# A change to a kernel

A Trainium2 kernel in raw Bass. Each change is traced through the code before it is run; then its result is given, and at the end why.

## The inputs

From the reference program:

~~~python
kernel_name = 'mk_flamingo_gated_d2_seqx_r4_c130c2'
~~~

The reference program's inputs, by name, type and shape:

~~~text
x: float32 [2, 512, 256]
ctx_1024: float32 [2, 1024, 256]
fside_1x1xSxS2_0: float32 [1, 1, 512, 1024]
mask_BxSxS2_bf1: bool [2, 512, 1024]
g_xattn: float32 [2]
g_ffn: float32 [2]
L0_xattn_wq: float32 [256, 256]
L0_xattn_bq: float32 [256]
L0_xattn_wk: float32 [256, 256]
L0_xattn_bk: float32 [256]
L0_xattn_wv: float32 [256, 256]
L0_xattn_bv: float32 [256]
L0_xattn_wo: float32 [256, 256]
L0_xattn_bo: float32 [256]
L0_ffn_ternary_weight: int32 [256, 256]
L0_ffn_bias: float32 [256]
L0_ffn_act_scale: float32 []
L1_xattn_Wq: float32 [1024, 256]
L1_xattn_Wk: float32 [1024, 256]
L1_xattn_Wv: float32 [1024, 256]
L1_xattn_Wp: float32 [256, 1024]
L1_ffn_gate_w: float32 [1024, 256]
L1_ffn_up_w: float32 [1024, 256]
L1_ffn_down_w: float32 [256, 1024]
L1_ffn_s_in: float32 [1]
L1_ffn_s_in_down: float32 [1]
~~~

## The kernel

This version passes the check below. Parts that the changes do not touch are left out, as marked.

~~~python
from contextlib import ExitStack
import concourse.bass as bass
from concourse import mybir
ALU = mybir.AluOpType
ACT = mybir.ActivationFunctionType
AX = mybir.AxisListType
F32 = mybir.dt.float32
F32R = mybir.dt.float32r
BF16 = mybir.dt.bfloat16
FP8 = mybir.dt.float8e4
U8 = mybir.dt.uint8
U32 = mybir.dt.uint32
I32 = mybir.dt.int32
RMAX = bass.bass_isa.ReduceOp.max
P = 128
B, SQ, SK, D = 2, 512, 1024, 256
DC = D // P
NQT = B * SQ // P
NKT = B * SK // P
QT = SQ // P
KC = SK // P
UT = 4
FF = 1024
BLK = 16
SLICE = 512
NSL = 3 * D * FF // (P * SLICE)
SLICE_STEPS = 14
EPS = 1e-5
MASKED = -(2.0 ** 100)
ROUND = 1.5 * 2.0 ** 23
GRID = 1.5 * 2.0 ** 22
QB = 127.0
FP4_MAX, FP8_MAX = 6.0, 448.0
ACC_E4 = 128.0
MIN_E4 = 2.0 ** -9
class Layer:
    def __init__(self, name, groups, heads, qscale, bias, passes):
        self.name, self.groups, self.heads = name, groups, heads
        self.width = w = P // heads
        self.qscale, self.bias, self.passes = qscale, bias, passes
        self.qtiles = UT // heads
        self.qw = self.qtiles * P
        self.units = QT // self.qtiles
        self.tiles = QT * heads
        self.phases = B * groups
        if passes == 2:
            self.q_slots = [(0, 0), (1, w)]
            self.k_slots = [(0, 0, 0), (0, w, 0), (1, 0, 1), (1, w, 1)]
        else:
            self.q_slots = [(0, 0), (0, w), (1, 2 * w), (1, 3 * w)]
            self.k_slots = [(0, 0, 0), (1, w, 0), (0, 2 * w, 0), (1, 3 * w, 0)]
        self.stack_dmas = heads * (len(self.q_slots) + 2 * len(self.k_slots))
        kinds = "first mid last end".split()
        self.steps = {kind: self.plan(kind) for kind in kinds}
        self.order = {kind: [x for after in self.steps[kind] for x in after if x[0] != "PV"]
                      for kind in kinds}
        self.by_dve = self.units
        self.by_act = len(self.order["mid"]) - self.units
    def plan(self, kind):
        if kind == "end":
            return [[("PV", -1, j) for j in range(UT)] + [("Y", -2), ("R", -1)], [("Y", -1)]]
        steps = []
        for t in range(self.tiles):
            u, j = t // UT, t % UT
            after = []
            if j == UT - 1 and self.exists(u - 2, kind):
                after.append(("Y", u - 2))
            if self.exists(u - 1, kind):
                after.append(("PV", u - 1, j))
            if kind != "last":
                v = UT if self.units == 2 else UT + 1
                after += {0: [("K", 0)], 1: [("K", 1)], 2: [("Q", 0)],
                          v: [("V", 0)], self.units * 2 + 1: [("V", 1)]}.get(t, [])
            if j == UT - 1 and self.exists(u - 1, kind):
                after.append(("R", u - 1))
            steps.append(after)
        return steps
    def exists(self, u, kind):
        return u >= 0 or kind != "first"
    def unit(self, g, b, u):
        return (g, b, u) if u >= 0 else (g if b else g - 1, 1 - b, self.units + u)
    def used(self, phase, what=None, kind="mid"):
        n = 0 if what is None else self.order[kind].index(what) + 1
        return 5 + phase * (self.by_act + self.by_dve) - 3 * (kind != "first") - 5 * (kind == "end") + n
    def taken(self, phase, what=None, kind="mid"):
        n = 0 if what is None else sum(x[0] != "Y" for x in self.order[kind][:self.order[kind].index(what) + 1])
        return 5 + phase * self.by_act - (kind != "first") - 5 * (kind == "end") + n
    def given(self, phase, kind="mid"):
        return 1 + phase * self.by_dve - 2 * (kind != "first")
    def projected(self, phase, what):
        if is_static(phase, 0):
            return PROJECTIONS.index(what) + 1
        return self.taken(phase - 1, what, "first" if is_static(phase, 1) else "mid")
    def run(self, eng, phase):
        phase(0, 0, "first")
        phase(0, 1, "mid")
        with eng.Fori(1, self.groups - 1) as g:
            phase(g, 0, "mid")
            phase(g, 1, "mid")
        phase(self.groups - 1, 0, "mid")
        phase(self.groups - 1, 1, "last")
        phase(self.groups, 0, "end")
def is_static(v, n):
    return isinstance(v, int) and v == n
PROJECTIONS = [("K", 0), ("K", 1), ("Q", 0), ("V", 0), ("V", 1)]
L0 = Layer("l0", 4, 4, 0.25, True, 1)
L1 = Layer("l1", 8, 2, 0.0625, False, 2)
def build(nc, x, ctx, fside, mask, gates, w_l0, wo_l0, b_qk, b_v, b_o, w_tern, b_ffn, act_scale,
          w_l1, wo_l1, w_ff, s_in, s_in_down, ident, out):
    ident_in = ident
    with ExitStack() as st:
        def sb(name, shape, dt=F32):
            return st.enter_context(nc.sbuf_tensor(name, shape, dt))
        sems = {}
        def sem(name):
            sems[name] = st.enter_context(nc.semaphore(name))
            return sems[name]
# ... lines 118 to 144 left out
        def ab(name, shape, dt=F32):
            return big.enter_context(nc.sbuf_tensor(name, shape, dt))
# ... lines 147 to 151 left out
        with nc.sbuf_tensor("stage", [P, 6144], F32) as stage:
            pass
        k_stack = ab("k_stack", [P, B, 4, SK], F32R)
        q_stack = ab("q_stack", [P, B, 4, SQ], F32R)
        raw = ab("raw", [P, 3, SQ])
        halves = ab("halves", [P, 2, 3 * SQ], F32R)
        v_sb = ab("v_sb", [P, B, KC, P])
        attn = ab("attn", [P, B, SQ])
        w_in = ab("w_in", [P, 3, DC, P])
        w_out = ab("w_out", [P, D])
        diag = ab("diag", [P, UT * P])
        rsum = ab("rsum", [P, 2 * P])
        den = ab("den", [P, 2, UT])
        rec = ab("rec", [P, 2, UT])
# ... lines 166 to 178 left out
        def pt_tile(L, t, half):
            j = t % UT
            pt = probsT[:, (t // UT) % 2, :].rearrange("p (c h q) -> p c h q", c=KC, h=L.heads)
            at = (j // L.heads) * P
            return pt[:, half * 4:half * 4 + 4, j % L.heads, at:at + P]
        ff = ExitStack()
        def fb(name, shape, dt=F32):
            return ff.enter_context(nc.sbuf_tensor(name, shape, dt))
# ... lines 187 to 201 left out
        ps = [st.enter_context(nc.psum_tensor(n, s, F32)) for n, s in (
            ("ps_s", [P, 2, SK]), ("ps_t", [P, 2, 512]), ("ps_o", [P, 512]), ("ps_j", [P, 512]))]
        ps_s, ps_t, ps_o, ps_j = ps
# ... lines 205 to 207 left out
        G = {n: st.enter_context(nc.semaphore("s_" + n)) for n in names}
        S = {L.name: {n: st.enter_context(nc.semaphore(f"{L.name}_{n}")) for n in (
# ... lines 210 to 227 left out
        def turn_taken(k):
            if k < FF_W:
                return (G["turn_d"], k // 2 + 1) if k % 2 == 0 else (G["turn_a"], k // 2 + 1)
            return G["turn_a"], FF_W // 2 + k - FF_W + 1
        @block.sync
        def _(sp):
            sp.dma_start(ident[:, :], ident_in).then_inc(G["const"], 16)
            sp.dma_start(ctx_raw, ctx.rearrange("b (t p) d -> p (b t) d", p=P)).then_inc(G["ctx"], 16)
            sp.dma_start(x_sb[:, :, :], x.rearrange("b (t p) d -> p (b t) d", p=P)).then_inc(G["x"], 16)
            def weights(L, dst, src, g, what):
                sp.dma_start(dst[:, :], src[bass.ds(g, 1), :, :].rearrange("a p n -> (a p) n")
                             ).then_inc(S[L.name][what], 16)
            weights(L0, w_in, w_l0, 0, "w")
            weights(L0, w_out, wo_l0, 0, "wo")
            sp.dma_start(mask_u8, mask.rearrange("b (t p) k -> p (b t) k", p=P)).then_inc(G["mask"], 16)
            for dst, src in ((tg[:, :], gates.partition_broadcast(P)),
                             (bqk_sb[:, :, :], b_qk), (bv_sb[:, :], b_v),
                             (bo_sb[:, :], b_o.partition_broadcast(P)),
                             (bf_sb[:, :], b_ffn.partition_broadcast(P)),
                             (sc[:, 0:1], act_scale.partition_broadcast(P)),
                             (sc[:, 1:2], s_in.partition_broadcast(P)),
                             (sc[:, 2:3], s_in_down.partition_broadcast(P)),
                             (tern, w_tern.rearrange("(c p) o -> p c o", p=P))):
                sp.dma_start(dst, src).then_inc(G["small"], 16)
            for half in range(2):
                if half:
                    sp.wait_ge(G["wabs"], 1)
                sp.dma_start(w_abs_in, w_ff[:, half * NSL // 2:(half + 1) * NSL // 2, :]
                             ).then_inc(G["wraw"], 16)
            def load_slice(i):
                sp.wait_ge(G["wfp4"], SLICE_STEPS * i + 8)
                sp.dma_start(w_slice[:, :], w_ff[:, bass.ds(i, 1), :].rearrange("p a n -> p (a n)")
                             ).then_inc(G["wslice"], 16)
            def stack(L, b, nxt):
                s, w = S[L.name], L.width
                if not is_static(nxt, 0):
                    sp.wait_ge(s["scores"], L.tiles * (nxt - 1) + 1)
                for part in range(2):
                    cols = slice(part * 512, (part + 1) * 512)
                    sp.wait_ge(s["split"], 3 * nxt + part + 1)
                    for h in range(L.heads):
                        for half, row, k in L.k_slots:
                            sp.dma_start(k_stack[row:row + w, b, h * L.passes + k, cols].bitcast(F32),
                                         halves[h * w:h * w + w, half, cols].bitcast(F32)
                                         ).then_inc(s["stack"], 16)
                sp.wait_ge(s["split"], 3 * nxt + 3)
                for h in range(L.heads):
                    for half, row in L.q_slots:
                        sp.dma_start(q_stack[row:row + w, b, h, :].bitcast(F32),
                                     halves[h * w:h * w + w, half, SK:].bitcast(F32)
                                     ).then_inc(s["stack"], 16)
            def attention(L, src, src_out):
                s = S[L.name]
                def pair(g, slices=False):
                    if slices:
                        load_slice(2 * g - 2)
                    stack(L, 1, 2 * g + 1)
                    if slices:
                        load_slice(2 * g - 1)
                    if not is_static(g, L.groups - 1):
                        kind = "first" if is_static(g, 0) else "mid"
                        sp.wait_ge(s["use"], L.used(2 * g, ("V", 1), kind))
                        weights(L, w_in, src, g + 1, "w")
                    if not is_static(g, 0):
                        sp.wait_ge(s["use"], L.used(2 * g, ("Y", -1)))
                        weights(L, w_out, src_out, g, "wo")
                    if not is_static(g, L.groups - 1):
                        stack(L, 0, 2 * g + 2)
                stack(L, 0, 0)
                if L is L0:
                    sp.wait_ge(G["mb0"], QT)
                    sp.wait_ge(G["mb1"], QT)
                pair(0)
                with sp.Fori(1, L.groups - 1) as g:
                    pair(g, L is L1)
                pair(L.groups - 1)
            attention(L0, w_l0, wo_l0)
            sp.wait_ge(S["l0"]["max"], L0.tiles * L0.phases)
            sp.dma_start(bias_sb[:, :, :], fside.rearrange("a b (t p) k -> p (a b t) k", p=P)
                         ).then_inc(G["fside"], 16)
            sp.wait_ge(S["l0"]["out_d"], L0.by_dve * L0.phases + 1)
            weights(L1, w_in, w_l1, 0, "w")
            weights(L1, w_out, wo_l1, 0, "wo")
            attention(L1, w_l1, wo_l1)
            o = out.rearrange("b (t p) d -> p (b t) d", p=P)
            for i in range(NQT):
                sp.wait_ge(G["final"], i + 1)
                sp.dma_start(o[:, i, :], x_sb[:, i, :]).then_inc(G["out"], 16)
            sp.wait_ge(G["out"], 16 * NQT)
        @block.gpsimd
        def _(pool):
            pool.memset(ones[:, :], 1.0).then_inc(G["ones"], 1)
            pool.wait_ge(G["const"], 16)
            pool.tensor_copy(ident_bf[:, :], ident[:, :]).then_inc(G["identbf"], 1)
            def split(L, nxt, c):
                s = S[L.name]
                cols = slice(c * SQ, (c + 1) * SQ)
                if not is_static(nxt, 0):
                    pool.wait_ge(s["stack"], 16 * L.stack_dmas * nxt)
                pool.wait_ge(s["out_a"], L.projected(nxt, PROJECTIONS[c]))
                pool.tensor_tensor(halves[:, 1, cols], raw[:, c, :], halves[:, 0, cols].bitcast(F32),
                                   ALU.subtract).then_inc(s["split"], 1)
            def spread(L, ph, u, kind):
                s = S[L.name]
                pool.wait_ge(s["rec"], ph * L.units + u + 2)
                if L.exists(u - 1, kind):
                    pool.wait_ge(s["use"], L.used(ph, ("R", u - 1), kind))
                pool.tensor_tensor(
                    diag[:, :].rearrange("p (t n) -> p t n", n=P),
                    ident[:, :].unsqueeze(1).to_broadcast([P, UT, P]),
                    rec[:, u % 2, :].unsqueeze(2).to_broadcast([P, UT, P]), ALU.mult).then_inc(s["diag"], 1)
            def attention(L):
                s = S[L.name]
                pool.sem_inc(s["diag"], 2)
                for c in range(3):
                    split(L, 0, c)
                if L is L0:
                    pool.wait_ge(G["mask"], 16)
                    for t in range(QT, 2 * QT):
                        pool.tensor_scalar(mask_bias[:, t, :], mask_u8[:, t, :], -MASKED, MASKED,
                                           ALU.mult, ALU.add).then_inc(G["mb1"], 1)
                def phase(g, b, kind):
                    ph = 2 * g + b
                    if kind in ("first", "mid"):
                        for c in range(3):
                            split(L, ph + 1, c)
                    if kind != "end":
                        for u in range(L.units):
                            spread(L, ph, u, kind)
                L.run(pool, phase)
# ... lines 358 to 362 left out
        def _(pe):
            def turn(first, n, pieces, dt, wait):
                for i in range(n):
                    k = first + i
# ... lines 367 to 372 left out
                    for q, piece in enumerate(pieces(i)):
                        mm = pe.transpose(bank[:, q * P:(q + 1) * P], piece,
                                          (ident_bf if dt is BF16 else ident)[:, :])
                    mm.then_inc(G["turn"], 1)
            def rows_first(src, per):
                return lambda i: [src[:, 4 * (i % per) + q, (i // per) * P:(i // per + 1) * P]
                                  for q in range(4)]
            def project(L, what, b):
                kind, part = what
                for i in range(4 if kind == "V" else 1):
                    for c in range(DC):
                        if kind == "V":
                            at = b * SK + (part * 4 + i) * P
                            mm = pe.matmul(ps_j[:, i * P:(i + 1) * P], ctxT[:, c, at:at + P],
                                           w_in[:, 2, c, :], start=(c == 0), stop=(c == DC - 1))
                        elif kind == "K":
                            at = b * SK + part * 512
                            mm = pe.matmul(ps_j[:, :], w_in[:, 1, c, :], ctxT[:, c, at:at + 512],
                                           start=(c == 0), stop=(c == DC - 1))
                        else:
                            mm = pe.matmul(ps_j[:, :], w_in[:, 0, c, :],
                                           xnT[:, c, b * SQ:(b + 1) * SQ],
                                           start=(c == 0), stop=(c == DC - 1))
                mm.then_inc(S[L.name]["use"], 1)
            def scores(L, b, t, n):
                s = S[L.name]
                h, qc = t % L.heads, t // L.heads
                if n is not None:
                    pe.wait_ge(s["max"], n - 1)
                for half in range(2):
                    for k in range(L.passes):
                        mm = pe.matmul(ps_s[:, t % 2, half * 512:(half + 1) * 512],
                                       q_stack[:, b, h, qc * P:(qc + 1) * P],
                                       k_stack[:, b, h * L.passes + k, half * 512:(half + 1) * 512],
                                       start=(k == 0), stop=(k == L.passes - 1))
                mm.then_inc(s["scores"], 1)
            def values(L, g, b, u, part):
                s, w, ph = S[L.name], L.width, 2 * g + b
                k = ph * L.units + u
                _, b, own = L.unit(g, b, u)
                if part == 0:
                    pe.wait_ge(s["copied_d"], UT * (k + 1) + 1)
                    pe.wait_ge(s["copied_a"], UT * (k + 1) + 1)
                    pe.wait_ge(s["attn"], k + 1)
                    pe.wait_ge(s["out_a"], L.projected(ph if u >= 0 else ph - 1, ("V", 1)))
                at = (own % 2) * 256
                pt = probsT[:, own % 2, :].rearrange("p (c h q) -> p c h q", c=KC, h=L.heads)
                for c in range(part * KC // UT, (part + 1) * KC // UT):
                    for h in range(L.heads):
                        mm = pe.matmul(ps_o[h * w:(h + 1) * w, at:at + L.qw],
                                       v_sb[:, b, c, h * w:(h + 1) * w], pt[:, c, h, :],
                                       start=(c == 0), stop=(c == KC - 1), skip_group_check=True)
                if part == UT - 1:
                    mm.then_inc(s["pv"], 1)
            def attention(L):
                s = S[L.name]
                pe.sem_inc(s["turned"], 8)
                pe.sem_inc(s["pv"], 2)
                pe.sem_inc(s["scores"], 1)
                pe.wait_ge(s["w"], 16)
                for i, what in enumerate(PROJECTIONS):
                    if i:
                        pe.wait_ge(s["out_a"], i)
                    project(L, what, 0)
                pe.wait_ge(s["stack"], 16 * L.stack_dmas)
                scores(L, 0, 0, None)
                scores(L, 0, 1, None)
                scores(L, 0, 2, 2)
                def phase(g, b, kind):
                    ph = 2 * g + b
                    by_act, by_dve = L.taken(ph, None, kind), L.given(ph, kind)
                    for t, after in enumerate(L.steps[kind]):
                        n = ph * L.tiles + t
                        if kind != "end":
                            if t + 3 < L.tiles:
                                scores(L, b, t + 3, n + 3)
                            elif kind != "last":
                                if t + 3 == L.tiles:
                                    pe.wait_ge(s["stack"], 16 * L.stack_dmas * (ph + 2))
                                scores(L, 1 - b, t + 3 - L.tiles, n + 3)
                            pe.wait_ge(s["probs"], n + 1)
                            for half in range(2):
                                pe.wait_ge(s["copied_a" if half else "copied_d"], n + 1)
                                for c in range(4):
                                    at = (half * 4 + c) * P
                                    mm = pe.transpose(ps_t[:, half, c * P:(c + 1) * P],
                                                      probs[:, t % 4, at:at + P], ident[:, :])
                                mm.then_inc(s["turned"], 1)
                        for what in after:
                            what_kind, u = what[0], what[1]
                            if what_kind == "PV":
                                values(L, g, b, u, what[2])
                                continue
                            group, batch, own = L.unit(g, b, u)
                            if what_kind == "R":
                                pe.wait_ge(s["diag"], ph * L.units + u + 3)
                            elif what_kind == "Y":
                                pe.wait_ge(s["attn"], ph * L.units + u + 2)
                                pe.wait_ge(s["wo"], 16 * (group + 1))
                            elif what == ("K", 0):
                                pe.wait_ge(s["w"], 16 * (g + b + 1))
                            pe.wait_ge(s["out_a"], by_act)
                            pe.wait_ge(s["out_d"], by_dve)
                            if what_kind == "R":
                                w = L.width
                                for h in range(L.heads):
                                    mm = pe.matmul(ps_j[h * w:(h + 1) * w, 0:L.qw], ones[:, 0:w],
                                                   diag[:, h * L.qw:(h + 1) * L.qw],
                                                   start=True, stop=True, skip_group_check=True)
                                mm.then_inc(s["use"], 1)
                            elif what_kind == "Y":
                                for i in range(L.qtiles):
                                    at = own * L.qw + i * P
                                    mm = pe.matmul(ps_j[:, i * D:(i + 1) * D], attn[:, batch, at:at + P],
                                                   w_out[:, :], start=True, stop=True)
                                mm.then_inc(s["use"], 1)
                            else:
                                project(L, what, 1 - b)
                            if what_kind == "Y":
                                by_dve += 1
                            else:
                                by_act += 1
                L.run(pe, phase)
# ... lines 496 to 507 left out
            for i in range(NQT):
                if i >= 2:
                    pe.wait_ge(G["y0_out"], i - 1)
                for c in range(DC):
                    mm = pe.matmul(ps_s[:, i % 2, 0:D], x_intT[:, c, i * P:(i + 1) * P], w_ffn0[:, c, :],
                                   start=(c == 0), stop=(c == DC - 1))
                mm.then_inc(G["y0"], 1)
            turn(L1_X, 4, rows_first(xn, 2), F32, lambda i: pe.wait_ge(G["xn"], 2 * NQT + 4 * (i % 2) + 4))
            pe.wait_ge(*turn_taken(FF_W - 2))
# ... lines 517 to 522 left out
            def weight_pieces(i):
                m, j = i // 4, i % 4
                if m < 2:
                    return [w_in_rows[:, 8 * m + 4 * (j % 2) + q, (j // 2) * P:(j // 2 + 1) * P] for q in range(4)]
                return [w_ff_rows[:, q % 2, (2 * j + q // 2) * P:(2 * j + q // 2 + 1) * P] for q in range(4)]
            pe.wait_ge(S["l1"]["out_d"], L1.by_dve * L1.phases + 1)
            turn(FF_W, 12, weight_pieces, BF16, lambda i: pe.wait_ge(G["wfp4"], SLICE_STEPS * (NSL + 1)))
            def up(i):
                for j in range(2):
                    if i:
                        pe.wait_ge(G["hid" if j else "silu"], i)
                    for half in range(2):
                        for c in range(DC):
                            mm = pe.matmul(ps_s[:, j, half * 512:(half + 1) * 512],
                                           xqT[:, c, i * P:(i + 1) * P],
                                           guT[:, j, c, half * 512:(half + 1) * 512],
                                           start=(c == 0), stop=(c == DC - 1))
                    mm.then_inc(G["up"], 1)
            def down(i):
                pe.wait_ge(G["quant"], 3 + i)
# ... lines 543 to 545 left out
                for c in range(FF // P):
                    mm = pe.transpose(bank[:, c * P:(c + 1) * P], by_ff[:, i % 2, c * P:(c + 1) * P],
                                      ident_bf[:, :])
                mm.then_inc(G["turn"], 1)
                pe.wait_ge(G["hT"], i + 1)
                if i:
                    pe.wait_ge(G["final"], i)
                for c in range(FF // P):
                    mm = pe.matmul(ps_o[:, 0:D], hT[:, i % 2, c, :], dnT[:, c, :],
                                   start=(c == 0), stop=(c == FF // P - 1))
                mm.then_inc(G["down"], 1)
            def turn_x(half):
                turn(FF_X + 2 * half, 2, lambda c: [by_in[:, 4 * half + q, c * P:(c + 1) * P] for q in range(4)],
                     BF16, lambda c: pe.wait_ge(G["quant"], half + 1))
                pe.wait_ge(*turn_taken(FF_X + 2 * half + 1))
# ... lines 561 to 568 left out
        def _(act):
            def turn_out(first, n, dst):
                for i in range(n):
                    k = first + i
                    if turn_taken(k)[0] is G["turn_a"]:
                        act.wait_ge(G["turn"], k + 1)
                        o, bank = dst(i, ps_t[:, k % 2, :])
                        act.activation(o, bank, ACT.Copy).then_inc(G["turn_a"], 1)
            def attention(L):
                s = S[L.name]
                def exp(t, n, unit, wait):
                    act.wait_ge(s["max"], n + 1)
                    if wait:
                        act.wait_ge(s["rec"], unit)
                    j = t % UT
                    j = (j % L.heads) * L.qtiles + j // L.heads
                    act.activation(probs[:, t % 4, :], probs[:, t % 4, :], ACT.Exp, scale=-1.0,
                                   bias=negmax[:, t % 4:t % 4 + 1],
                                   accum_out=den[:, (t // UT) % 2, j:j + 1]).then_inc(s["probs"], 1)
                def take(what, g, b, nxt):
                    kind, part = what
                    if kind == "V":
                        if not is_static(nxt, 0):
                            act.wait_ge(s["pv"], 2 + L.units * (nxt - 1))
                        act.activation(v_sb[:, b, 4 * part:4 * part + 4, :],
                                       ps_j[:, :].rearrange("p (c n) -> p c n", n=P),
                                       ACT.Copy).then_inc(s["out_a"], 1)
                    else:
                        c = PROJECTIONS.index(what)
                        if not is_static(nxt, 0):
                            act.wait_ge(s["split"], 3 * (nxt - 1) + c + 1)
                            act.wait_ge(s["stack"], 16 * L.stack_dmas * nxt)
                        act.nop(nofuse=True)
                        bias = bqk_sb[:, 0 if kind == "Q" else 1, bass.ds(g, 1)] if L.bias else 0.0
                        scale = L.qscale if kind == "Q" else 1.0
                        act.activation(halves[:, 0, c * SQ:(c + 1) * SQ], ps_j[:, :], ACT.Identity,
                                       bias=bias, scale=scale)
                        act.activation(raw[:, c, :], ps_j[:, :], ACT.Identity, bias=bias,
                                       scale=scale).then_inc(s["out_a"], 1)
                act.sem_inc(s["copied_a"], 1)
                for i, what in enumerate(PROJECTIONS):
                    act.wait_ge(s["use"], i + 1)
                    take(what, 0, 0, 0)
                exp(0, 0, 0, False)
                exp(1, 1, 0, False)
                def take_sums(k, use):
                    act.wait_ge(s["use"], use)
                    act.wait_ge(s["attn"], k + 1)
                    act.activation(rsum[:, 0:L.qw], ps_j[:, 0:L.qw], ACT.Copy).then_inc(s["out_a"], 1)
                def phase(g, b, kind):
                    ph = 2 * g + b
                    if kind == "end":
                        take_sums(ph * L.units - 2, L.used(ph, None, kind))
                        take_sums(ph * L.units - 1, L.used(ph, ("R", -1), kind))
                        return
                    for t in range(L.tiles):
                        n = ph * L.tiles + t
                        if t + 2 < L.tiles:
                            exp(t + 2, n + 2, ph * L.units + (t + 2) // UT, (t + 2) % UT == 0)
                        elif kind != "last":
                            exp(t + 2 - L.tiles, n + 2, (ph + 1) * L.units, t + 2 == L.tiles)
                        if t == 0 and kind != "first":
                            take_sums(ph * L.units - 2, L.used(ph, None, kind))
                        for what in L.steps[kind][t - 1] if t else []:
                            if what[0] == "R":
                                take_sums(ph * L.units + what[1], L.used(ph, what, kind))
                            elif what[0] in ("K", "Q", "V"):
                                act.wait_ge(s["use"], L.used(ph, what, kind))
                                take(what, g + b, 1 - b, ph + 1)
                        act.wait_ge(s["turned"], 8 + 2 * n + 2)
                        act.wait_ge(s["pv"], ph * L.units + t // UT + 1)
                        act.activation(pt_tile(L, t, 1), ps_t[:, 1, :].rearrange("p (c q) -> p c q", q=P),
                                       ACT.Copy).then_inc(s["copied_a"], 1)
                L.run(act, phase)
            def layernorm():
                act.wait_ge(G["var"], ln[0] + 1)
                act.activation(rstd[:, 1, :], rstd[:, 0, :], ACT.Sqrt).then_inc(G["sd"], 1)
                ln[0] += 1
# ... lines 647 to 661 left out
            def weight_out(i, bank):
                m, j = i // 4, i % 4
                bank = bank.bitcast(BF16)[:, 0:512]
                if m < 2:
                    return guT[:, m, j // 2, (j % 2) * 512:(j % 2 + 1) * 512], bank
                return dnT[:, 2 * j:2 * j + 2, :].rearrange("p c n -> p (c n)"), bank
            turn_out(FF_W, 12, weight_out)
            def silu(i):
                act.wait_ge(G["up"], 2 * i + 1)
                if i >= 2:
                    act.wait_ge(G["hid"], i - 1)
                act.activation(sig[:, i % 2, :], ps_s[:, 0, :], ACT.Silu,
                               scale=gsc[:, 3, 0:1]).then_inc(G["silu"], 1)
# ... lines 675 to 688 left out
        def _(dve):
            count = [0]
            def then(ins):
                count[0] += 1
                ins.then_inc(G["dve"], 1)
                dve.wait_ge(G["dve"], count[0])
            def turn_out(first, n, dst):
                for i in range(n):
                    k = first + i
                    if turn_taken(k)[0] is G["turn_d"]:
                        dve.wait_ge(G["turn"], k + 1)
                        o, bank = dst(i, ps_t[:, k % 2, :])
                        dve.tensor_copy(o, bank).then_inc(G["turn_d"], 1)
# ... lines 702 to 738 left out
            def quantise(i, step):
# ... lines 740 to 749 left out
                def blocks(v):
                    return v.rearrange("p (b e) -> p b e", e=BLK)
                def spread(v):
                    return v.unsqueeze(2).to_broadcast([P, SLICE // BLK, BLK])
                if step == 0:
                    ins = dve.tensor_reduce(r[0], blocks(w_slice[:, :]), AX.X, ALU.max,
                                            apply_absolute_value=True)
                elif step == 1:
                    ins = dve.tensor_scalar(r[1], r[0], scales6[:, bass.ds(i, 1)], FP8_MAX, ALU.mult, ALU.min)
                elif step == 2:
                    dve.tensor_scalar(lo, r[1], ACC_E4, None, ALU.min, saturate=False)
                    ins = dve.tensor_scalar(hi, r[1], ACC_E4, 0.5, ALU.max, ALU.mult, saturate=False)
                elif step == 3:
                    ins = dve.scalar_tensor_tensor(out=r[2], in0=hi, scalar=2.0, in1=lo,
                                                   op0=ALU.mult, op1=ALU.add)
                elif step == 4:
                    dve.tensor_scalar(r[3], r[2], -ACC_E4, None, ALU.add)
                    ins = dve.tensor_scalar(r[4], r[2], -ACC_E4, MIN_E4, ALU.add, ALU.max)
                elif step == 5:
                    ins = dve.reciprocal(r[5], r[4])
                elif step == 6:
                    ins = dve.tensor_scalar(r[5], r[5], scales_up[:, bass.ds(i, 1)], None, ALU.mult)
                elif step == 7:
                    ins = dve.tensor_tensor(blocks(a), blocks(w_slice[:, :]), spread(r[5]), ALU.mult)
                elif step == 8:
                    ins = dve.tensor_scalar(m.bitcast(U32), a.bitcast(U32), 0x7F800000, None, ALU.bitwise_and)
                elif step == 9:
                    ins = dve.tensor_scalar(m, m, 1.0, None, ALU.max)
                elif step == 10:
                    ins = dve.scalar_tensor_tensor(out=t, in0=m, scalar=GRID, in1=a, op0=ALU.mult, op1=ALU.add)
                elif step == 11:
                    ins = dve.scalar_tensor_tensor(out=t, in0=m, scalar=-GRID, in1=t, op0=ALU.mult, op1=ALU.add)
                elif step == 12:
                    ins = dve.tensor_scalar(t, t, FP4_MAX, -FP4_MAX, ALU.min, ALU.max)
                else:
                    ins = dve.tensor_tensor(blocks(w_fp4[:, bass.ds(i, 1), :].rearrange("p a n -> p (a n)")),
                                            blocks(t), spread(r[3]), ALU.mult)
                ins.then_inc(G["wfp4"], 1)
            def attention(L, gate):
                s = S[L.name]
                for name in ("rec", "copied_d", "attn", "out_d"):
                    dve.sem_inc(s[name], 1)
                def maxima(b, t, n):
                    dve.wait_ge(s["scores"], n + 2)
                    dve.wait_ge(s["turned"], 8 + 2 * (n - 3))
                    dve.nop(nofuse=True)
                    qc = t // L.heads
                    bias = mask_bias[:, b * QT + qc, :] if L is L0 else bias_sb[:, qc, :]
                    dve.tensor_tensor_reduce(out=probs[:, t % 4, :], in0=ps_s[:, t % 2, :], in1=bias,
                                             scale=-1.0, scalar=3.0e38, op0=ALU.add, op1=ALU.min,
                                             accum_out=negmax[:, t % 4:t % 4 + 1]).then_inc(s["max"], 1)
                def sums(ph, u, n):
                    dve.wait_ge(s["probs"], n + 1)
                    dve.wait_ge(s["diag"], ph * L.units + u + 1)
                    dve.reciprocal(rec[:, u % 2, :], den[:, u % 2, :]).then_inc(s["rec"], 1)
                def normalise(g, b, u, taken):
                    k = (2 * g + b) * L.units + u
                    group, batch, own = L.unit(g, b, u)
                    dve.wait_ge(s["pv"], k + 3)
                    dve.wait_ge(s["out_a"], taken)
                    dst = attn[:, batch, own * L.qw:(own + 1) * L.qw]
                    at = (own % 2) * 256
                    ins = dve.tensor_tensor(dst, ps_o[:, at:at + L.qw], rsum[:, 0:L.qw], ALU.mult)
                    if L.bias:
                        ins.then_inc(s["norm"], 1)
                        dve.wait_ge(s["norm"], k + 1)
                        ins = dve.tensor_scalar(dst, dst, bv_sb[:, bass.ds(group, 1)], None, ALU.add)
                    ins.then_inc(s["attn"], 1)
                def residual(g, b, u, kind):
                    ph = 2 * g + b
                    _, batch, own = L.unit(g, b, u)
                    dve.wait_ge(s["use"], L.used(ph, ("Y", u), kind))
                    dve.wait_ge(s["out_d"], L.by_dve * ph + u + 1)
                    for i in range(L.qtiles):
                        xt = x_sb[:, batch * QT + own * L.qtiles + i, :]
                        ins = dve.scalar_tensor_tensor(out=xt, in0=ps_j[:, i * D:(i + 1) * D], scalar=gate,
                                                       in1=xt, op0=ALU.mult, op1=ALU.add)
                    ins.then_inc(s["out_d"], 1)
                maxima(0, 0, 0)
                maxima(0, 1, 1)
                def phase(g, b, kind):
                    ph = 2 * g + b
                    if kind == "end":
                        normalise(g, b, -2, L.taken(ph, None, kind))
                        residual(g, b, -2, kind)
                        normalise(g, b, -1, L.taken(ph, ("R", -1), kind))
                        residual(g, b, -1, kind)
                        return
                    weights = L is L1 and not isinstance(g, int)
                    for t, after in enumerate(L.steps[kind]):
                        n, u, j = ph * L.tiles + t, t // UT, t % UT
                        if t + 2 < L.tiles:
                            maxima(b, t + 2, n + 2)
                        elif kind != "last":
                            maxima(1 - b, t + 2 - L.tiles, n + 2)
                        if weights:
                            quantise(ph - 2, 2 * t)
                        dve.wait_ge(s["turned"], 8 + 2 * n + 1)
                        dve.wait_ge(s["pv"], ph * L.units + u + 1)
                        dve.tensor_copy(pt_tile(L, t, 0), ps_t[:, 0, :].rearrange("p (c q) -> p c q", q=P)
                                        ).then_inc(s["copied_d"], 1)
                        if j == 0 and L.exists(u - 2, kind):
                            taken = L.taken(ph, ("R", u - 2), kind) if u else L.taken(ph, None, kind)
                            normalise(g, b, u - 2, taken)
                        if j == UT - 1:
                            sums(ph, u, n)
                        for what in after:
                            if what[0] == "Y":
                                residual(g, b, what[1], kind)
                        if weights:
                            quantise(ph - 2, 2 * t + 1)
                L.run(dve, phase)
                dve.wait_ge(s["out_d"], L.by_dve * L.phases + 1)
            dve.wait_ge(G["x"], 16)
            layernorm()
# ... lines 865 to 892 left out
            dve.tensor_scalar(sc[:, 10:11], sc[:, 8:9], 3.0e38, None, ALU.min)
            dve.wait_ge(G["xn"], 2 * NQT - 0 if False else 2 * NQT)
            dve.memset(x_int, 0.0)
            then(dve.tensor_scalar(x_rnd, xn, sc[:, 9:10], ROUND, ALU.mult, ALU.add))
# ... lines 897 to 902 left out
            for i in range(NQT):
                dve.wait_ge(G["y0"], i + 1)
                ins = dve.scalar_tensor_tensor(out=y_tmp[:, i % 2, :], in0=ps_s[:, i % 2, 0:D],
                                               scalar=sc[:, 10:11], in1=bf_sb[:, :],
                                               op0=ALU.mult, op1=ALU.add)
                ins.then_inc(G["y0_out"], 1)
                dve.wait_ge(G["y0_out"], i + 1)
                ins = dve.scalar_tensor_tensor(out=x_sb[:, i, :], in0=y_tmp[:, i % 2, :], scalar=tg[:, 2:3],
# ... lines 911 to 917 left out
            layernorm()
            def fp4(src, n, scale6, scale_up, dst):
                nb = n // BLK
                def blocks(v):
                    return v.rearrange("p (b e) -> p b e", e=BLK)
                def spread(v):
                    return v.unsqueeze(2).to_broadcast([P, nb, BLK])
# ... lines 925 to 950 left out
            def residual(i):
                dve.wait_ge(G["down"], i + 1)
                dve.scalar_tensor_tensor(out=x_sb[:, i, :], in0=ps_o[:, 0:D], scalar=sc[:, 11:12],
                                         in1=x_sb[:, i, :], op0=ALU.mult, op1=ALU.add
                                         ).then_inc(G["final"], 1)
# ... lines 956 to 969 left out
def kernel(**inputs):
# ... lines 971 to 973 left out
    v = {k: np.asarray(a) for k, a in inputs.items()}
    def rows_in(w, groups, heads):
        width = P // heads
        d = w.shape[0] // (groups * heads)
        out = np.zeros((groups, heads, width) + w.shape[1:], w.dtype)
        out[:, :, :d] = w.reshape((groups, heads, d) + w.shape[1:])
        return out.reshape((groups, P) + w.shape[1:])
    def in_weights(ws, L):
        g = [rows_in(w, L.groups, L.heads).transpose(0, 2, 1).reshape(L.groups, DC, P, P) for w in ws]
        return np.ascontiguousarray(np.stack(g, 1).transpose(0, 3, 1, 2, 4)).reshape(L.groups, P, -1)
    def rows_by_partition(w):
        return w.reshape(-1, P, w.shape[1]).transpose(1, 0, 2).reshape(P, -1, SLICE)
# ... lines 986 to 1008 left out
    for name in list(arrays):
        arrays[name + "_dram"] = a = np.ascontiguousarray(arrays.pop(name))
        args[name] = nc.dram_tensor(name + "_dram", a.shape, mybir.dt.from_np(a.dtype), kind="ExternalInput").ap()
    out = nc.dram_tensor("out", v["x"].shape, F32, kind="ExternalOutput").ap()
# ... lines 1013 to 1016 left out
~~~

## The check

Each version is built for the chip and then run in the instruction-level simulator with its race detector on. The run must end, and the outputs must be finite and agree with the reference within bounds. A version can fail by a data race, a semaphore race, a deadlock, NaN or inf, wrong values, a read of memory that it has not written, or a refusal by the build. The simulator fills memory that was never written with NaN and refuses most reads of bytes that still belong to an earlier tile.

## Change 1, to the kernel above

~~~diff
--- before.py
+++ after.py
@@ -21,6 +21,7 @@
 KC = SK // P
 UT = 4
 FF = 1024
+PV_PARTS = ((0, 2), (2, 5), (5, 8))
 BLK = 16
 SLICE = 512
 NSL = 3 * D * FF // (P * SLICE)
@@ -49,7 +50,7 @@
         else:
             self.q_slots = [(0, 0), (0, w), (1, 2 * w), (1, 3 * w)]
             self.k_slots = [(0, 0, 0), (1, w, 0), (0, 2 * w, 0), (1, 3 * w, 0)]
-        self.stack_dmas = heads * (len(self.q_slots) + 2 * len(self.k_slots))
+        self.stack_dmas = heads * (len(self.q_slots) + len(self.k_slots))
         kinds = "first mid last end".split()
         self.steps = {kind: self.plan(kind) for kind in kinds}
         self.order = {kind: [x for after in self.steps[kind] for x in after if x[0] != "PV"]
@@ -58,15 +59,15 @@
         self.by_act = len(self.order["mid"]) - self.units
     def plan(self, kind):
         if kind == "end":
-            return [[("PV", -1, j) for j in range(UT)] + [("Y", -2), ("R", -1)], [("Y", -1)]]
+            return [[("PV", -1, part) for part in range(len(PV_PARTS))] + [("Y", -2), ("R", -1)], [("Y", -1)]]
         steps = []
         for t in range(self.tiles):
             u, j = t // UT, t % UT
             after = []
             if j == UT - 1 and self.exists(u - 2, kind):
                 after.append(("Y", u - 2))
-            if self.exists(u - 1, kind):
-                after.append(("PV", u - 1, j))
+            if j and self.exists(u - 1, kind):
+                after.append(("PV", u - 1, j - 1))
             if kind != "last":
                 v = UT if self.units == 2 else UT + 1
                 after += {0: [("K", 0)], 1: [("K", 1)], 2: [("Q", 0)],
@@ -262,14 +263,12 @@
                 s, w = S[L.name], L.width
                 if not is_static(nxt, 0):
                     sp.wait_ge(s["scores"], L.tiles * (nxt - 1) + 1)
-                for part in range(2):
-                    cols = slice(part * 512, (part + 1) * 512)
-                    sp.wait_ge(s["split"], 3 * nxt + part + 1)
-                    for h in range(L.heads):
-                        for half, row, k in L.k_slots:
-                            sp.dma_start(k_stack[row:row + w, b, h * L.passes + k, cols].bitcast(F32),
-                                         halves[h * w:h * w + w, half, cols].bitcast(F32)
-                                         ).then_inc(s["stack"], 16)
+                sp.wait_ge(s["split"], 3 * nxt + 2)
+                for h in range(L.heads):
+                    for half, row, k in L.k_slots:
+                        sp.dma_start(k_stack[row:row + w, b, h * L.passes + k, :].bitcast(F32),
+                                     halves[h * w:h * w + w, half, 0:SK].bitcast(F32)
+                                     ).then_inc(s["stack"], 16)
                 sp.wait_ge(s["split"], 3 * nxt + 3)
                 for h in range(L.heads):
                     for half, row in L.q_slots:
@@ -284,13 +283,14 @@
                     stack(L, 1, 2 * g + 1)
                     if slices:
                         load_slice(2 * g - 1)
-                    if not is_static(g, L.groups - 1):
-                        kind = "first" if is_static(g, 0) else "mid"
-                        sp.wait_ge(s["use"], L.used(2 * g, ("V", 1), kind))
-                        weights(L, w_in, src, g + 1, "w")
-                    if not is_static(g, 0):
-                        sp.wait_ge(s["use"], L.used(2 * g, ("Y", -1)))
-                        weights(L, w_out, src_out, g, "wo")
+                    for load in (("w", "wo") if L is L1 else ("wo", "w")):
+                        if load == "w" and not is_static(g, L.groups - 1):
+                            kind = "first" if is_static(g, 0) else "mid"
+                            sp.wait_ge(s["use"], L.used(2 * g, ("V", 1), kind))
+                            weights(L, w_in, src, g + 1, "w")
+                        if load == "wo" and not is_static(g, 0):
+                            sp.wait_ge(s["use"], L.used(2 * g, ("Y", -1)))
+                            weights(L, w_out, src_out, g, "wo")
                     if not is_static(g, L.groups - 1):
                         stack(L, 0, 2 * g + 2)
                 stack(L, 0, 0)
@@ -413,16 +413,15 @@
                 if part == 0:
                     pe.wait_ge(s["copied_d"], UT * (k + 1) + 1)
                     pe.wait_ge(s["copied_a"], UT * (k + 1) + 1)
-                    pe.wait_ge(s["attn"], k + 1)
+                    pe.wait_ge(s["attn"], k + 2)
                     pe.wait_ge(s["out_a"], L.projected(ph if u >= 0 else ph - 1, ("V", 1)))
-                at = (own % 2) * 256
                 pt = probsT[:, own % 2, :].rearrange("p (c h q) -> p c h q", c=KC, h=L.heads)
-                for c in range(part * KC // UT, (part + 1) * KC // UT):
+                for c in range(*PV_PARTS[part]):
                     for h in range(L.heads):
-                        mm = pe.matmul(ps_o[h * w:(h + 1) * w, at:at + L.qw],
+                        mm = pe.matmul(ps_o[h * w:(h + 1) * w, 0:L.qw],
                                        v_sb[:, b, c, h * w:(h + 1) * w], pt[:, c, h, :],
                                        start=(c == 0), stop=(c == KC - 1), skip_group_check=True)
-                if part == UT - 1:
+                if part == len(PV_PARTS) - 1:
                     mm.then_inc(s["pv"], 1)
             def attention(L):
                 s = S[L.name]
@@ -467,7 +466,7 @@
                             if what_kind == "R":
                                 pe.wait_ge(s["diag"], ph * L.units + u + 3)
                             elif what_kind == "Y":
-                                pe.wait_ge(s["attn"], ph * L.units + u + 2)
+                                pe.wait_ge(s["attn"], ph * L.units + u + 3)
                                 pe.wait_ge(s["wo"], 16 * (group + 1))
                             elif what == ("K", 0):
                                 pe.wait_ge(s["w"], 16 * (g + b + 1))
@@ -613,7 +612,7 @@
                 exp(1, 1, 0, False)
                 def take_sums(k, use):
                     act.wait_ge(s["use"], use)
-                    act.wait_ge(s["attn"], k + 1)
+                    act.wait_ge(s["attn"], k + 2)
                     act.activation(rsum[:, 0:L.qw], ps_j[:, 0:L.qw], ACT.Copy).then_inc(s["out_a"], 1)
                 def phase(g, b, kind):
                     ph = 2 * g + b
@@ -787,7 +786,7 @@
                 ins.then_inc(G["wfp4"], 1)
             def attention(L, gate):
                 s = S[L.name]
-                for name in ("rec", "copied_d", "attn", "out_d"):
+                for name in ("rec", "copied_d", "attn", "attn", "out_d"):
                     dve.sem_inc(s[name], 1)
                 def maxima(b, t, n):
                     dve.wait_ge(s["scores"], n + 2)
@@ -808,8 +807,7 @@
                     dve.wait_ge(s["pv"], k + 3)
                     dve.wait_ge(s["out_a"], taken)
                     dst = attn[:, batch, own * L.qw:(own + 1) * L.qw]
-                    at = (own % 2) * 256
-                    ins = dve.tensor_tensor(dst, ps_o[:, at:at + L.qw], rsum[:, 0:L.qw], ALU.mult)
+                    ins = dve.tensor_tensor(dst, ps_o[:, 0:L.qw], rsum[:, 0:L.qw], ALU.mult)
                     if L.bias:
                         ins.then_inc(s["norm"], 1)
                         dve.wait_ge(s["norm"], k + 1)
~~~

### Trace

1. The hunks in order.
   - `PV_PARTS = ((0, 2), (2, 5), (5, 8))`: new constant of chunk ranges.
   - `stack_dmas`: `2 * len(self.k_slots)` becomes `len(self.k_slots)`; feeds thresholds on `stack`.
   - `plan`: PV has three parts, at j = 1, 2, 3, and three in "end".
   - `stack`: one full-width DMA per K slot, after one wait on `split`; touches `k_stack`, `halves`.
   - `pair`: L0 loads `wo` before `w`; L1 keeps `w` before `wo`.
   - `values`: `attn` wait k+2, output `ps_o[..., 0:L.qw]`, chunks from `PV_PARTS`, `pv` on the third part.
   - Y on PE: `attn` wait +3. `take_sums`: `attn` wait k+2.
   - DVE: `attn` is seeded twice; `normalise` reads `ps_o[:, 0:L.qw]`.

2. Constants. L0: heads 4, w 32, qtiles 1, qw 128, units 4, tiles 16, phases 8. L1: heads 2, w 64, qtiles 2, qw 256, units 2, tiles 8, phases 16. `PV_PARTS` is a module global above `class Layer`, so `plan` can use it.

3. Stack counts. L0 issues 4 heads × 4 K slots = 16 K DMAs plus 4 × 4 = 16 Q DMAs, 32 in all; the formula gives 4 × (4 + 4) = 32. L1 issues 2 × 4 + 2 × 2 = 12; the formula gives 2 × (2 + 4) = 12. The waits on PE (`16 * L.stack_dmas`, then `(ph + 2)`), on ScalarE (`* nxt`) and on Pool (`* nxt`) all use the same attribute. Each is a full total of all stacks issued so far, so no partial sum of several DMAs is relied on. Can stack nxt+1 increments fill in for stack nxt? Its first DMA needs `split` at 3*(nxt+1)+2, and Pool's split for nxt+1 first waits `16 * L.stack_dmas * nxt` with the larger nxt, so the earlier stack has finished.

4. Stack data. Source `halves[h*w:h*w+w, half, 0:SK]` is 1024 of 1536 columns; destination `k_stack[row:row+w, b, slot, :]` is also 1024 columns, both fp32 views. Are both column halves written? `split` ≥ 3*nxt+2 follows Pool's c = 0 and c = 1 instructions. Each core takes them in order, and an instruction completes only when all eight cores finish. Each Pool instruction waited for `out_a` at its projection, attached to the second ScalarE activation; that queue is strict FIFO, and the preceding `halves[:, 0]` write comes before it. Pool also reads that half, exactly as these waits order it. The Q columns are still guarded by 3*nxt+3.

5. Is the longer K copy safe against readers? The wait `scores` ≥ tiles*(nxt-1)+1, with seed 1, means tiles*(nxt-1) tiles have completed, which includes all of phase nxt-2, the last user of that batch. For L0 nxt = 2 it is 17, or 16 tiles. Could waiting for K1 before moving K0 close a cycle? PE projects K1 at t = 1 after `out_a`; ScalarE's take for K1 waits on the previous stack only, not this one. The first need for this stack is PE at t + 3 == tiles, t = 13 in L0 and 5 in L1, while Q was projected at t = 2. No cycle appears.

6. Plan trips. L0 "mid": t=0 K0; t=1 PV(-1,0), K1; t=2 PV(-1,1), Q; t=3 Y(-2), PV(-1,2), R(-1); t=5 PV(0,0), V0; t=7 Y(-1), PV(0,2), R(0); t=9 PV(1,0), V1; t=15 Y(1), PV(2,2), R(2). "first" emits no PV for t < 4. "end" emits parts 0, 1, 2 of unit -1. Each unit gets chunks 0-1, 2-4, 5-7, all eight once; start is at c = 0, stop at c = 7, and `pv` rises once with part 2. `order` drops PV, and the relative order of the rest is unchanged, so `used` and `taken` are unchanged.

7. The `attn` values. `normalise` raises it once per unit (with bias the first op raises `norm`). Seed 2 plus count. `values` for k waits k+2, hence k normalised units, 0..k-1. For k=0 it is 2, the seed; for k=1 it is 3, after unit 0; for the last L0 unit k=31 it is 33. Y(u) waits ph*units+u+3, so count u+1 in that phase includes unit u. `take_sums(k)` waits k+2, so unit k-1 no longer needs `rsum`. Every printed wait moved by one with the seed; the order is the old one.

8. Does one `ps_o` buffer lose a result? PV k's part 0 writes columns 0:qw only after normalise k-1 by the wait above; `normalise` for k waits `pv` ≥ k+3, seed 2 plus k+1 groups. So PE writing and DVE reading alternate, with no bank collision. The head outputs start at partitions 0, 32, 64, 96 in L0 and 0, 64 in L1. The PSUM page of the Trainium skill says that a first matmul clears written bits for the bank over the quadrants written, so one head's start leaves another head's bits alone. Matmuls between parts go to `ps_s`, `ps_t`, `ps_j`, different banks. At 256 fp32 columns, L1's output fits the bank.

9. Does the shift of PV to j = 1 starve someone? Normalise of u-2 is at DVE step j = 0 and needs PV(u-2), issued by j = 3 of the previous unit, and R(u-2), issued in that same step and taken by ScalarE at t=4u before its copy. ScalarE's take needs normalise of u-3, already in the past. PE reaches PV(u-1,0) at 4u+1 and waits for DVE's 4u work, which does not need anything PE issues later. At a phase start, L1 unit -2 has R at the previous t=7, and `take_sums` runs at t=0. No cycle.

10. `probsT` reuse: copies of unit u wait `pv` ≥ ph*units+u+1, so PV through u-2 is complete; the slot alternates by parity, with units even. PV(u-1) waits `copied_d` and `copied_a` at UT*(k+1)+1, all four tiles. `v_sb`: V for nxt waits `pv` ≥ 2+units*ph, meaning PV(-1) is complete; it is issued by PE at t=3, before V0 at 4 or 5.

11. Weight order. L0: Y(-1) is at t=7 and V1 at t=9, so `wo` first never waits on something held back by `w`. `wo` for group g is needed by Y(0) at t=11; it is loaded after the last read of group g-1 at t=7, with total 16*(g+1). `w` for g+1 follows V1 of phase 2g, the last reader of group g; K0 of phase 2g+1 waits 16*(g+2), matching initial plus g+1 loads. Pair 0 loads only `w`, the last pair only `wo`. L1: V1 at t=5, Y(-1) at t=7, unchanged order.

12. Left-out lines: `turn`, `down`'s bank choice and the interlude between layers are partly hidden; no printed text there names `attn` or `stack`. The printed `down` uses `ps_o` in columns 0:D, after attention.

13. Weighing. No fault follows from the printed lines. The riskiest new access is PE's part 0 of PV k overwriting `ps_o[:, 0:qw]`, where unit k-1 stood; `pe.wait_ge(s["attn"], k + 2)` with the doubled seed closes it. Next is the full-width K copy, closed by `3 * nxt + 2` and the matching totals. The forecast is a pass.

Verdict before the run: it passes the check (chance of passing: 93 in 100).

### Result

The version passed the check.

## Why change 1 passed

A near version failed with a data race:

~~~text
PsumBankConflict: PSUM bank conflict (core 0): DVE READ(ps_o) and the earlier PE WRITE(ps_o) both use PSUM bank 6, partitions 0-31, and nothing orders them: the earlier instruction is PE instruction #221 and engine DVE is only synchronized with PE instructions through #212.
Prior Instruction I-1189 :  PE Matmult out=[dt.float32@ps_o_set+256:[[512, 32], [1, 128]]] in=[dt.float32@probsT_set+4608:[[8192, 128], [1, 128]], dt.float32@v_sb_set+128:[[2048, 128], [1, 32]]] start_tensor_calc=False stop_tensor_calc=False tile_size=(128, 32) tile_position=(0, 0) 
[cut]
~~~

From that version to this one (the hunks that bear on the fault; 4 others are left out):

~~~diff
--- before.py
+++ after.py
@@ -413,14 +414,13 @@
                     pe.wait_ge(s["copied_d"], UT * (k + 1) + 1)
                     pe.wait_ge(s["copied_a"], UT * (k + 1) + 1)
-                    pe.wait_ge(s["attn"], k + 1)
+                    pe.wait_ge(s["attn"], k + 2)
                     pe.wait_ge(s["out_a"], L.projected(ph if u >= 0 else ph - 1, ("V", 1)))
-                at = (own % 2) * 256
                 pt = probsT[:, own % 2, :].rearrange("p (c h q) -> p c h q", c=KC, h=L.heads)
-                for c in range(part * KC // UT, (part + 1) * KC // UT):
+                for c in range(*PV_PARTS[part]):
                     for h in range(L.heads):
-                        mm = pe.matmul(ps_o[h * w:(h + 1) * w, at:at + L.qw],
+                        mm = pe.matmul(ps_o[h * w:(h + 1) * w, 0:L.qw],
                                        v_sb[:, b, c, h * w:(h + 1) * w], pt[:, c, h, :],
                                        start=(c == 0), stop=(c == KC - 1), skip_group_check=True)
-                if part == UT - 1:
+                if part == len(PV_PARTS) - 1:
                     mm.then_inc(s["pv"], 1)
             def attention(L):
~~~

All of `ps_o` is one PSUM bank, so PE may write unit k there only after DVE has read unit k-1. The line is `pe.wait_ge(s["attn"], k + 2)`: with `"attn"` seeded twice it demands k finished normalises, units 0 to k-1. In return, `normalise` waits `pv` at k + 3, which is two seeds plus k + 1 groups, so write and read alternate.

The near version kept `k + 1`, and no printed hunk from it to this one changes the seed, so it already had the double seed. That demands only k-1 normalises, so PV of unit k could run beside the DVE read of unit k-1. It also kept two column ranges (`at = (own % 2) * 256`), which keep the bytes apart but not the bank. Its message shows a PE write at `ps_o_set+256`, 128 columns wide, with `probsT_set+4608` and `v_sb_set+128`: L0, chunk 1, head 0, an odd unit, part 0. The DVE instruction is not printed; it is likely the `normalise` read of the even unit before it, columns 0 to 127.

The deciding rule is stated by the message (bank 6, partitions 0-31, unordered) and by the PSUM page: guard by bank and quadrant, not by address. Once the wait forces alternation, the single column range is safe. The base kernel was protected by one seed with `k + 1`, also k normalises.

The trace in hindsight. The forecast was right. Steps 7 and 8 decided it: seed 2 with `k + 2` gives k normalises, and `pv` at k + 3 gives the return order. Step 4 leans on ScalarE's strict FIFO to place the first `halves` write before the increment on the second activation; the Trainium skill states the queue order, not that the earlier write has landed, and this pair also stands in the base kernel. Step 12 rested on left-out lines. The pass settles, for the simulator only, the doubts about the full-width K copy, the new `stack_dmas` totals, the `wo` before `w` order and a possible cycle from PV starting at j = 1. No chip run is shown: not run.

To carry over. When a semaphore's seed changes, recount every wait on it as completed events, and for PSUM readers and writers require that order per bank and quadrant even where the columns are disjoint.
